# A change to a kernel

A Trainium2 kernel in raw Bass. Each change is traced through the code before it is run; then its result is given, and at the end why.

## The inputs

From the reference program:

~~~python
kernel_name = 'mk_flamingo_gated_d1_seqx_r4_d6c0cb'
~~~

The reference program's inputs, by name, type and shape:

~~~text
x: float32 [8, 256, 256]
ctx_1024: float32 [8, 120, 256]
mask_Bx1xS2_bk0: bool [8, 1, 120]
g_xattn: float32 [1]
g_ffn: float32 [1]
L0_xattn_W_out: float32 [256, 256]
L0_xattn_scale: float32 []
L0_xattn_log_C: float32 []
L0_ffn_W_gate: float32 [256, 8]
L0_ffn_W_in: float32 [8, 256, 1024]
L0_ffn_b_in: float32 [8, 1024]
L0_ffn_W_out: float32 [8, 1024, 256]
L0_ffn_b_out: float32 [8, 256]
~~~

## The kernel

This version passes the check below. Parts that the changes do not touch are left out, as marked.

~~~python
from contextlib import ExitStack
import concourse.bass as bass
from concourse import mybir
def flamingo_layer(nc, x, keys_dram, vals_dram, mask_cols, scalars, wo_t, w_gate, w_in, b_in,
                   w_out, b_out, out):
    f32 = mybir.dt.float32
    f32r = mybir.dt.float32r
    bf16 = mybir.dt.bfloat16
    i32 = mybir.dt.int32
    u32 = mybir.dt.uint32
    u8 = mybir.dt.uint8
    ALU = mybir.AluOpType
    ACT = mybir.ActivationFunctionType
    AX = mybir.AxisListType
    P = 128
    B, S, D = x.shape
    NK = vals_dram.shape[1]
    H = 16
    DH = D // H
    DC = D // P
    ST = S // P
    NT = B * ST
    TOK = B * S
    E = w_gate.shape[1]
    F = w_in.shape[2]
    FC = F // P
    TOPK = 2
    PARTS = ((0, 0), (0, 1), (1, 0))
    EPS = 1e-5
    MASKED = -1e30
    EXP_ROOM = 80.0
    ROWS = 32
    RG = P // ROWS
    PH = ROWS // DH
    GH = 4
    NG = H // GH
    SLOT = 256
    SS = SLOT // P
    MAXT = TOPK * TOK // SLOT + E
    PAY = D + 4
    NB = TOK // SLOT
    NPAIR = E // 2
    NC = 4
    CAP = TOK + SLOT
    NC = 4
    LOADS = [(0, ST), (ST, 2 * ST), (2 * ST, NT // 2), (NT // 2, NT)]
    HP = FC // 2
    slots_dram = nc.dram_tensor("slot_rows", (E * CAP, PAY), f32, kind="Internal").ap()
    sums_dram = nc.dram_tensor("sum_rows", (TOK + SLOT, D), f32, kind="Internal").ap()
    with ExitStack() as stack:
        first_half = stack.enter_context(ExitStack())
        def sb(name, shape, dt=f32, until=stack):
            return until.enter_context(nc.sbuf_tensor(name, shape, dt))
        def sem(name):
            return stack.enter_context(nc.semaphore(name))
        def pair_of(make):
            return [make(0), make(1)]
# ... lines 58 to 60 left out
        scal2 = sb("scal2", [P, 4])
# ... lines 62 to 64 left out
        wg_sb = sb("wg_sb", [P, DC, E])
        xn = sb("xn", [P, ST, D])
        bn1 = sb("bn1", [P, ST, 6])
        mv1 = sb("mv1", [P, ST, 2])
        ve1 = sb("ve1", [P, ST])
        rstd1 = sb("rstd1", [P, ST])
# ... lines 71 to 73 left out
        rstd2 = sb("rstd2", [P, ST])
        minus_half = sb("minus_half", [P, ST])
        pay = pair_of(lambda i: sb(f"pay{i}", [P, ST, PAY]))
        lg = sb("lg", [P, ST, E])
        top_v = sb("top_v", [P, ST, 8])
        top_i = sb("top_i", [P, ST, 8], u32)
        idx = sb("idx", [P, TOPK, ST])
        gap = sb("gap", [P, ST])
        egap = sb("egap", [P, ST])
        den = sb("den", [P, ST])
        onehot = sb("onehot", [P, TOPK, ST, E])
        member = sb("member", [P, ST, E], bf16)
        base = sb("base", [P, ST, E])
# ... lines 87 to 91 left out
        tri = sb("tri", [P, P], bf16)
        all_ones = sb("all_ones", [P, P], bf16)
        tok_id = sb("tok_id", [P, NT])
# ... lines 95 to 103 left out
        TOTAL = 2 * E - 1
# ... lines 105 to 119 left out
        probs = sb("probs", [NK, 2, H, S], until=first_half)
        keys_raw = sb("keys_raw", [P, B, DC * PH, NK], until=first_half)
        keys = pair_of(lambda i: sb(f"keys{i}", [P, 2, DC * PH, NK], f32r, until=first_half))
        vals = sb("vals", [NK, B, H, ROWS], until=first_half)
        ones_pad = sb("ones_pad", [NK, PH, ROWS], until=first_half)
        q_t = pair_of(lambda i: sb(f"q_t{i}", [P, 2, DC, S], f32r, until=first_half))
        inv_sum = sb("inv_sum", [P, DC, S], until=first_half)
        att_t = sb("att_t", [P, DC, S], until=first_half)
        xn2_t = sb("xn2_t", [P, DC, S], until=first_half)
        wo_sb = sb("wo_sb", [P, DC, D], until=first_half)
# ... lines 130 to 137 left out
        bank = stack.enter_context(nc.psum_tensor("bank", [P, 8, 512], f32))
        SC = bank[:, 0:4, :]
        TQ = bank[:, 4, :]
        AT = bank[:, 5, :]
        AV = bank[:, 6, :]
        SV = bank[:, 7, :]
        HB = [bank[:, i, :] for i in range(HP)]
        XT = bank[:, 4, :]
        YB = [bank[:, 6 + s, :] for s in range(SS)]
        def sems(*names):
            return [sem(n) for n in names]
        x_in = [sem(f"x_in{c}") for c in range(len(LOADS))]
# ... lines 150 to 152 left out
        khi_done, klo_done, ones_done = sems("khi_done", "klo_done", "ones_done")
        ident_done, consts_done, pool_step, base_ready, pad_done = sems(
            "ident_done", "consts_done", "pool_step", "base_ready", "pad_done")
        scal_done, c_done, shift_done = sems("scal_done", "c_done", "shift_done")
        bn1_done, mv1_done, ve1_done, rstd1_done, xn_done, tq_done, q_high, q_low = sems(
            "bn1_done", "mv1_done", "ve1_done", "rstd1_done", "xn_done", "tq_done", "q_high", "q_low")
        sc_done, tanh_done, exp_done, av_done, inv_done, att_done = sems(
            "sc_done", "tanh_done", "exp_done", "av_done", "inv_done", "att_done")
        proj_done, x2_done, bn2_done, mv2_done, ve2_done, rstd2_done, xn2_done = sems(
            "proj_done", "x2_done", "bn2_done", "mv2_done", "ve2_done", "rstd2_done", "xn2_done")
        t2_done, xn2_t_done, gate_done, lg_done, topv_done, topi_done, gap_done, egap_done = sems(
            "t2_done", "xn2_t_done", "gate_done", "lg_done", "topv_done", "topi_done", "gap_done", "egap_done")
        idx_done, w_done = sems("idx_done", "w_done")
        onehot_done, member_done, rank_done, base_done, rank_read, pos_done, picked_done, den_done = sems(
            "onehot_done", "member_done", "rank_done", "base_done", "rank_read", "pos_done", "picked_done",
# ... lines 168 to 185 left out
        def value(eng, v):
            return eng.to_reg(v)
        def later(b, n):
            return type(b) is not int or b >= n
        def end_with_pad(eng, e, done):
            row = eng.value_load(plan[0:1, 2 * E + e:2 * E + e + 1], min_val=e * CAP, max_val=e * CAP + TOK)
            eng.dma_start(slots_dram[bass.ds(row, SLOT), :].rearrange("(s p) w -> p s w", p=P), pad[:, :, :]
                          ).then_inc(done, 16)
        def low_w_out_on(eng, e, i):
            eng.wait_ge(w_out_high, e + 1)
            eng.tensor_tensor(w_out_sb[i][:, 1, :, :], w_out_raw[i][:, :, :], w_out_sb[i][:, 0, :, :], ALU.subtract
                              ).then_inc(w_out_low, 1)
        block = stack.enter_context(nc.Block())
        @block.sync
        def _(sp):
            def load_x(c):
                t0, t1 = LOADS[c]
                sp.dma_start(x_all[:, t0:t1, :], x_view[:, t0:t1, :]).then_inc(x_in[c], 16)
            def load_keys(b):
                sp.dma_start(keys_raw[:, b, :, :], keys_dram[b]).then_inc(keys_in[b], 16)
            def load_vals(b):
                sp.dma_start(vals[:, b, :, :], vals_dram[b]).then_inc(vals_in[b], 16)
            load_x(0)
            load_keys(0)
# ... lines 210 to 233 left out
            def load_slots(e):
                first = sp.value_load(plan[0:1, bass.ds(e, 1)], min_val=0, max_val=MAXT)
                count = sp.value_load(plan[0:1, bass.ds(e + 3 * E, 1)], min_val=1, max_val=NB)
                with sp.Fori(0, count) as t:
                    sp.wait_ge(xs_free, first + t + 1)
                    sp.dma_start(xs[:, :, :], slots_view[e, t]).then_inc(xs_in, 16)
            def next_weights(e, i):
                sp.wait_ge(w_in_low, e + 1)
                sp.dma_start(w_in_raw[i][:, :, :], w_in_view[e + 2]).then_inc(w_in_in[i], 16)
                sp.wait_ge(w_out_low, e + 1)
                sp.dma_start(w_out_raw[i][:, :, :], w_out_view[e + 2]).then_inc(w_out_in[i], 16)
# ... lines 245 to 265 left out
        def _(pool):
            pool.memset(minus_half[:, :], -0.5).then_inc(pool_step, 1)
            pool.memset(ident[:, :], 0.0).then_inc(pool_step, 1)
            pool.wait_ge(pool_step, 2)
            pool.affine_select(out=ident[:, :], in_=ident[:, :], compare_op=ALU.not_equal, fill=1.0, base=0,
                               pattern=[[-1, P]], channel_multiplier=1).then_inc(ident_done, 1)
            pool.memset(ones_pad[:, :, :], 0.0).then_inc(pool_step, 1)
            pool.wait_ge(pool_step, 3)
            for p in range(PH):
                pool.memset(ones_pad[:, p, p * DH:(p + 1) * DH], 1.0).then_inc(ones_done, 1)
            def rstd(b, mv, ve, done_in, ve_done, r, done_out):
                pool.wait_ge(done_in, b + 1)
                pool.tensor_scalar(ve[:, :], mv[:, :, 1], EPS, None, ALU.add).then_inc(ve_done, 1)
                pool.wait_ge(ve_done, b + 1)
                pool.tensor_tensor(r[:, :], ve[:, :], minus_half[:, :], ALU.pow).then_inc(done_out, 1)
            def send(b):
                pool.wait_ge(slots_done, b + 1)
                for k in range(TOPK):
                    for s in range(ST):
                        pool.indirect_dma_start(
                            out=slots_dram,
                            out_offset=bass.IndirectOffsetOnAxis(ap=slot_i[b % 2][:, k, s:s + 1], axis=0),
                            in_=pay[b % 2][:, s, :], in_offset=None).then_inc(sent[b % 2], 16)
            def step(b):
                if 0 <= b - 1 < B:
                    rstd(b - 1, mv2, ve2, mv2_done, ve2_done, rstd2, rstd2_done)
                if b + 2 < B:
                    rstd(b + 2, mv1, ve1, mv1_done, ve1_done, rstd1, rstd1_done)
                if 0 <= b - 2:
                    send(b - 2)
            rstd(0, mv1, ve1, mv1_done, ve1_done, rstd1, rstd1_done)
            rstd(1, mv1, ve1, mv1_done, ve1_done, rstd1, rstd1_done)
            step(0)
            pool.memset(ones[:, :], 1.0).then_inc(pool_step, 1)
            pool.wait_ge(pool_step, 4)
            pool.tensor_copy(all_ones[:, :], ones[:, :])
            pool.affine_select(out=tri[:, :], in_=ones[:, :], compare_op=ALU.is_gt, fill=0.0, base=0,
                               pattern=[[1, P]], channel_multiplier=-1)
# ... lines 304 to 313 left out
            for s in range(SS):
                pool.iota(pad[:, s, D + 3:D + 4], [[0, 1]], base=TOK + s * P, channel_multiplier=1,
                          allow_small_or_imprecise_dtypes=True).then_inc(pad_done, 1)
            for b in range(2, B + 2):
                step(b)
# ... lines 319 to 321 left out
            def results(t):
                after = value(pool, t + 1)
                pool.wait_ge(plan_done, 1)
                pool.wait_ge(y_sb_done, after)
                for s in range(SS):
                    pool.indirect_dma_start(
                        out=sums_dram, out_offset=bass.IndirectOffsetOnAxis(ap=dest_i[:, s:s + 1], axis=0),
                        in_=y_sb[:, s, :], in_offset=None, compute_op=ALU.add).then_inc(y_sent, 16)
                pool.wait_ge(y_sent, t * (16 * SS) + 16 * SS)
                pool.nop().then_inc(y_free, 1)
            def expert(e, i, more=True):
                if more:
                    low_w_out_on(pool, e + 1, 1 - i)
                first = pool.value_load(plan[0:1, bass.ds(e, 1)], min_val=0, max_val=MAXT)
                end = pool.value_load(plan[0:1, bass.ds(e + E, 1)], min_val=1, max_val=MAXT)
                with pool.Fori(first, end) as t:
                    results(t)
# ... lines 339 to 344 left out
        def _(act):
            act.dma_start(scal[:, :], scalars.partition_broadcast(P)).then_inc(scal_in, 16)
            act.dma_start(mask_u8[:, :], mask_cols).then_inc(mask_in, 16)
            act.wait_ge(scal_in, 16)
            act.activation(scal2[:, 2:4], scal[:, 2:4], ACT.Tanh).then_inc(scal_done, 1)
            act.activation(scal2[:, 0:1], scal[:, 0:1], ACT.Copy, scale=float(DH) ** -0.5
                           ).then_inc(scal_done, 1)
            act.activation(scal2[:, 1:2], scal[:, 1:2], ACT.Exp).then_inc(c_done, 1)
            act.wait_ge(scal_done, 2)
            act.wait_ge(c_done, 1)
            def queries(b):
                act.wait_ge(tq_done, b + 1)
                if b >= 2:
                    act.wait_ge(sc_done, (b - 1) * NG)
                act.activation(q_t[b % 2][:, 0, :, :], TQ.rearrange("p (c q) -> p c q", c=DC), ACT.Copy
                               ).then_inc(q_high, 1)
            def bounded(b, g):
                if g == 0 and b >= 2:
                    act.wait_ge(av_done, 2 * (b - 1))
                act.wait_ge(sc_done, b * NG + (g + 1))
                act.activation(probs[:, b % 2, g * GH:(g + 1) * GH, :],
                               SC[0:NK, 2 * (g % 2):2 * (g % 2) + 2, :].rearrange("k r (h q) -> k (r h) q", q=S),
                               ACT.Tanh, scale=scal2[0:NK, 0:1]).then_inc(tanh_done, 1)
            def weigh(b, half):
                if b == 0 and half == 0:
                    act.wait_ge(shift_done, 3)
                act.wait_ge(tanh_done, b * NG + (2 * half + 2))
                both = probs[:, b % 2, 2 * half * GH:(2 * half + 2) * GH, :]
                act.activation(both, both, ACT.Exp, bias=key_bias[:, b:b + 1], scale=scal2[0:NK, 1:2]
                               ).then_inc(exp_done, 1)
            def choice(b):
                act.wait_ge(gap_done, b + 1)
                act.activation(egap[:, :], gap[:, :], ACT.Exp).then_inc(egap_done, 1)
            def xn2_turned(b):
                act.wait_ge(t2_done, b + 1)
                if b >= 1:
                    act.wait_ge(gate_done, b)
                act.activation(xn2_t[:, :, :], TQ.rearrange("p (c q) -> p c q", c=DC), ACT.Copy
                               ).then_inc(xn2_t_done, 1)
            def step(b):
                if b < B:
                    bounded(b, 0)
                    bounded(b, 1)
                if b + 1 < B:
                    queries(b + 1)
                if b < B:
                    weigh(b, 0)
                    bounded(b, 2)
                    bounded(b, 3)
                    weigh(b, 1)
                if 0 <= b - 2:
                    choice(b - 2)
                if 0 <= b - 1 < B:
                    xn2_turned(b - 1)
            act.dma_start(wo_sb[:, :, :], wo_t.rearrange("(c p) f -> p c f", p=P)).then_inc(wo_in, 16)
            act.dma_start(wg_sb[:, :, :], w_gate.rearrange("(c p) e -> p c e", p=P)).then_inc(wg_in, 16)
            queries(0)
            step(0)
# ... lines 403 to 415 left out
            def expert(e, i):
                first = act.value_load(plan[0:1, bass.ds(e, 1)], min_val=0, max_val=MAXT)
                end = act.value_load(plan[0:1, bass.ds(e + E, 1)], min_val=1, max_val=MAXT)
                act.wait_ge(b_in_done, e + 1)
                with act.Fori(first, end) as t:
                    for m in range(0, FC, 2):
                        act.wait_ge(h_done, t * HP + (m // 2 + 1))
                        for out, done in ((hid_parts[:, 0], gelu_high), (hid, gelu_full)):
                            for k in range(2):
                                ins = act.activation(out[:, m + k, :], HB[m // 2][:, k * SLOT:(k + 1) * SLOT],
                                                     ACT.Gelu, bias=b_in_now[i][:, m + k:m + k + 1])
                            ins.then_inc(done, 1)
# ... lines 428 to 436 left out
        def _(dve):
            def rows(b, s):
                return x_all[:, b * ST + s, :]
            def stats(b, bn, mv, bnd, mvd):
                for s in range(ST):
                    ins = dve.bn_stats(bn[:, s, :], rows(b, s))
                ins.then_inc(bnd, 1)
                dve.wait_ge(bnd, b + 1)
                for s in range(ST):
                    ins = dve.bn_aggr(mv[:, s, :], bn[:, s, :])
                ins.then_inc(mvd, 1)
            def stats1(b):
                stats(b, bn1, mv1, bn1_done, mv1_done)
            def norm1(b):
                dve.wait_ge(rstd1_done, b + 1)
                if b >= 1:
                    dve.wait_ge(tq_done, b)
                for s in range(ST):
                    ins = dve.tensor_scalar(xn[:, s, :], rows(b, s), mv1[:, s, 0:1], rstd1[:, s:s + 1],
                                            ALU.subtract, ALU.mult)
                ins.then_inc(xn_done, 1)
            def split_keys(b):
                if b >= 2:
                    dve.wait_ge(sc_done, (b - 1) * NG)
                dve.wait_ge(keys_in[b], 16)
                dve.tensor_copy(keys[b % 2][:, 0, :, :], keys_raw[:, b, :, :]).then_inc(khi_done, 1)
                dve.wait_ge(khi_done, b + 1)
                dve.tensor_tensor(keys[b % 2][:, 1, :, :], keys_raw[:, b, :, :], keys[b % 2][:, 0, :, :], ALU.subtract
                                  ).then_inc(klo_done, 1)
            def low_query(b):
                dve.wait_ge(q_high, b + 1)
                dve.tensor_tensor(q_t[b % 2][:, 1, :, :], TQ.rearrange("p (c q) -> p c q", c=DC), q_t[b % 2][:, 0, :, :],
                                  ALU.subtract).then_inc(q_low, 1)
            def attend(b):
                dve.wait_ge(av_done, 2 * b + 2)
                dve.reciprocal(inv_sum[:, :, :], SV.rearrange("p (c q) -> p c q", c=DC)).then_inc(inv_done, 1)
                dve.wait_ge(inv_done, b + 1)
                if b >= 1:
                    dve.wait_ge(proj_done, b)
                dve.tensor_tensor(att_t[:, :, :], AV.rearrange("p (c q) -> p c q", c=DC), inv_sum[:, :, :], ALU.mult
                                  ).then_inc(att_done, 1)
            def residual(b):
                dve.wait_ge(proj_done, b + 1)
                both = x_all[:, b * ST:(b + 1) * ST, :]
                dve.scalar_tensor_tensor(both, AT.rearrange("p (s d) -> p s d", s=ST), scal2[:, 2:3], both,
                                         ALU.mult, ALU.add).then_inc(x2_done, 1)
                dve.wait_ge(x2_done, b + 1)
                stats(b, bn2, mv2, bn2_done, mv2_done)
            def norm2(b):
                if b >= 2:
                    dve.wait_ge(sent[b % 2], (b // 2) * (16 * TOPK * ST))
                dve.wait_ge(rstd2_done, b + 1)
                for s in range(ST):
                    ins = dve.tensor_scalar(pay[b % 2][:, s, 0:D], rows(b, s), mv2[:, s, 0:1], rstd2[:, s:s + 1],
                                            ALU.subtract, ALU.mult)
                ins.then_inc(xn2_done, 1)
            def choose(b):
                dve.wait_ge(gate_done, b + 1)
                dve.tensor_copy(lg[:, :, :], AT[:, 0:ST * E].rearrange("p (s e) -> p s e", s=ST)).then_inc(lg_done, 1)
                after = b + 1
                dve.wait_ge(lg_done, after)
                for s in range(ST):
                    ins = dve.max(top_v[:, s, :], lg[:, s, :])
                ins.then_inc(topv_done, 1)
                dve.wait_ge(topv_done, after)
                for s in range(ST):
                    ins = dve.max_index(top_i[:, s, :], top_v[:, s, :], lg[:, s, :])
                ins.then_inc(topi_done, 1)
                dve.tensor_tensor(gap[:, :], top_v[:, :, 1], top_v[:, :, 0], ALU.subtract).then_inc(gap_done, 1)
                dve.wait_ge(topi_done, after)
                dve.tensor_copy(idx[:, :, :].rearrange("p k s -> p s k"), top_i[:, :, 0:TOPK]).then_inc(idx_done, 1)
                dve.wait_ge(idx_done, after)
                dve.tensor_tensor(onehot[:, :, :, :].rearrange("p k s e -> p (k s) e"),
                                  idx[:, :, :].rearrange("p k s -> p (k s)").unsqueeze(2).to_broadcast([P, TOPK * ST, E]),
                                  e_iota[:, :, :], ALU.is_equal).then_inc(onehot_done, 1)
                dve.wait_ge(onehot_done, after)
                dve.tensor_tensor(member[:, :, :], onehot[:, 0, :, :], onehot[:, 1, :, :], ALU.add
                                  ).then_inc(member_done, 1)
            def slots(b):
                i = b % 2
                dve.wait_ge(egap_done, b + 1)
                dve.tensor_scalar(den[:, :], egap[:, :], 1.0, None, ALU.add).then_inc(den_done, 1)
                after = b + 1
                dve.wait_ge(rank_done, after)
                in_tile = AT[:, 0:ST * E].rearrange("p (s e) -> p s e", s=ST)
                of_tile = AT[:, ST * E:2 * ST * E].rearrange("p (s e) -> p s e", s=ST)
                dve.tensor_tensor(base[:, 1, :], base[:, 0, :], of_tile[:, 0, :], ALU.add).then_inc(base_done, 1)
                dve.wait_ge(den_done, 2 * b + 1)
                dve.reciprocal(den[:, :], den[:, :]).then_inc(den_done, 1)
                dve.wait_ge(base_done, b + 1)
                dve.tensor_tensor(pos[:, :, :], in_tile, base[:, :, :], ALU.add).then_inc(pos_done, 1)
                dve.wait_ge(den_done, 2 * b + 2)
                dve.tensor_scalar(pay[i][:, :, D], den[:, :], scal2[:, 3:4], None, ALU.mult).then_inc(w_done, 1)
                dve.wait_ge(pos_done, after)
                dve.tensor_tensor(base[:, 0, :], base[:, 1, :], of_tile[:, 1, :], ALU.add).then_inc(rank_read, 1)
                dve.tensor_tensor(picked[:, :, :, :].rearrange("p k s e -> p k (s e)"),
                                  onehot[:, :, :, :].rearrange("p k s e -> p k (s e)"),
                                  pos[:, :, :].rearrange("p s e -> p (s e)").unsqueeze(1).to_broadcast([P, TOPK, ST * E]),
                                  ALU.mult).then_inc(picked_done, 1)
                dve.wait_ge(w_done, after)
                dve.tensor_tensor(pay[i][:, :, D + 1], pay[i][:, :, D], egap[:, :], ALU.mult)
                dve.wait_ge(picked_done, after)
                dve.tensor_reduce(slot_f[:, :, :].rearrange("p k s -> p (k s)"),
                                  picked[:, :, :, :].rearrange("p k s e -> p (k s) e"), axis=AX.X, op=ALU.add
                                  ).then_inc(slot_done, 1)
                dve.tensor_copy(pay[i][:, :, D + 2], idx[:, 0, :])
                dve.tensor_copy(pay[i][:, :, D + 3], tok_id[:, b * ST:(b + 1) * ST])
                dve.wait_ge(slot_done, after)
                dve.tensor_copy(slot_i[i][:, :, :], slot_f[:, :, :]).then_inc(slots_done, 1)
            def b_in_of(e, i):
                dve.tensor_copy(b_in_now[i][:, :], b_in_sb[:, bass.ds(e, 1), :].squeeze(1)).then_inc(b_in_done, 1)
            def split_weights(e, i, n):
                dve.wait_ge(w_out_in[i], n * 16 + 16)
                dve.tensor_copy(w_out_sb[i][:, 0, :, :], w_out_raw[i][:, :, :]).then_inc(w_out_high, 1)
                dve.wait_ge(w_in_in[i], n * 16 + 16)
                dve.tensor_copy(w_in_sb[i][:, 0, :, :], w_in_raw[i][:, :, :]).then_inc(w_in_high, 1)
                dve.wait_ge(w_in_high, e + 1)
                dve.tensor_tensor(w_in_sb[i][:, 1, :, :], w_in_raw[i][:, :, :], w_in_sb[i][:, 0, :, :],
                                  ALU.subtract).then_inc(w_in_low, 1)
            dve.wait_ge(x_in[0], 16)
            stats1(0)
            norm1(0)
            split_keys(0)
            dve.wait_ge(x_in[1], 16)
            stats1(1)
            low_query(0)
# ... lines 563 to 566 left out
            dve.wait_ge(shift_done, 1)
            dve.tensor_scalar(shift[:, :], shift[:, :], 0.0, None, ALU.min).then_inc(shift_done, 1)
            dve.wait_ge(shift_done, 2)
            dve.wait_ge(mask_in, 16)
            dve.tensor_scalar(key_bias[:, :], mask_u8[:, :], MASKED, shift[0:NK, :], ALU.mult, ALU.add
                              ).then_inc(shift_done, 1)
            dve.memset(tail[:, :, :], 0.0).then_inc(xs_free, 1)
            dve.memset(wgt[:, :], 0.0).then_inc(yb_read, 1)
            def step(b):
                if 0 <= b - 1 < B:
                    attend(b - 1)
                if b + 1 < B:
                    split_keys(b + 1)
                    low_query(b + 1)
                if 0 <= b - 1 < B:
                    residual(b - 1)
                if b + 2 < B:
                    stats1(b + 2)
                if 0 <= b - 1 < B:
                    norm2(b - 1)
                if 0 <= b - 2:
                    choose(b - 2)
                if b + 2 < B:
                    norm1(b + 2)
                if 0 <= b - 2:
                    slots(b - 2)
            dve.wait_ge(x_in[2], 16)
            step(0)
            dve.wait_ge(scal_done, 2)
            step(1)
            dve.wait_ge(x_in[3], 16)
            dve.wait_ge(consts_done, 1)
            for b in range(2, B + 2):
                step(b)
            count = [0]
            def link(ins):
                count[0] += 1
                ins.then_inc(route_step, 1)
                dve.wait_ge(route_step, count[0])
            dve.wait_ge(rank_read, B)
            link(dve.tensor_tensor(filled[:, :], base[:, 0, :], first_row[:, :], ALU.subtract))
            link(dve.tensor_tensor(more[:, :, :], filled[:, :].unsqueeze(2).to_broadcast([P, E, NB]),
# ... lines 609 to 619 left out
            def turned(t):
                dve.wait_ge(tx_done, t + 1)
                turned_x = XT.rearrange("p (c q) -> p c q", c=DC)
                dve.tensor_copy(xs_t[:, 0, :, :], turned_x).then_inc(xs_high, 1)
                dve.wait_ge(xs_high, t + 1)
                dve.tensor_tensor(xs_t[:, 1, :, :], turned_x, xs_t[:, 0, :, :], ALU.subtract).then_inc(xs_t_done, 1)
            def keep_tail(t):
                if later(t, 1):
                    dve.wait_ge(meta_step, 5 * t)
                dve.tensor_copy(tail[:, :, :], xs[:, :, D:PAY]).then_inc(xs_free, 1)
            def meta(e, t):
                dve.wait_ge(xs_free, t + 2)
                dve.tensor_scalar(second[:, :], tail[:, :, 2], e_iota[:, 0, bass.ds(e, 1)], None, ALU.not_equal
                                  ).then_inc(meta_step, 1)
                dve.tensor_tensor(wdiff[:, :], tail[:, :, 1], tail[:, :, 0], ALU.subtract).then_inc(meta_step, 1)
                dve.wait_ge(meta_step, 5 * t + 2)
                dve.tensor_tensor(wdiff[:, :], wdiff[:, :], second[:, :], ALU.mult).then_inc(meta_step, 1)
                dve.tensor_copy(dest_f[:, :], tail[:, :, 3]).then_inc(meta_step, 1)
                dve.wait_ge(meta_step, 5 * t + 4)
                dve.tensor_tensor(wgt[:, :], wdiff[:, :], tail[:, :, 0], ALU.add).then_inc(meta_step, 1)
            def expert(e, i, n, more=True):
                first = dve.value_load(plan[0:1, bass.ds(e, 1)], min_val=0, max_val=MAXT)
                end = dve.value_load(plan[0:1, bass.ds(e + E, 1)], min_val=1, max_val=MAXT)
# ... lines 643 to 674 left out
        def _(pe):
            def turn(dst, src):
                for s in range(ST):
                    for c in range(DC):
                        ins = pe.transpose(dst[:, c * S + s * P:c * S + (s + 1) * P], src[:, s, c * P:(c + 1) * P],
                                           ident[:, :])
                return ins
            def turn_queries(b):
                pe.wait_ge(xn_done, b + 1)
                if b >= 3:
                    pe.wait_ge(xn2_t_done, b - 2)
                elif b >= 1:
                    pe.wait_ge(q_low, b)
                turn(TQ, xn).then_inc(tq_done, 1)
            def scores(b, g):
                if g == 0:
                    pe.wait_ge(klo_done, b + 1)
                    pe.wait_ge(q_low, b + 1)
                if b * NG + g >= 2:
                    pe.wait_ge(tanh_done, b * NG + g - 1)
                k, q, c = keys[b % 2], q_t[b % 2], g // 2
                for p in range(PH):
                    for k_part, q_part in PARTS:
                        for r in range(2):
                            rows = slice((2 * (g % 2) + r) * ROWS, (2 * (g % 2) + r + 1) * ROWS)
                            ins = pe.matmul(SC[0:NK, 2 * (g % 2) + r, p * S:(p + 1) * S],
                                            k[rows, k_part, c * PH + p, :], q[rows, q_part, c, :],
                                            start=((k_part, q_part) == PARTS[0]), stop=((k_part, q_part) == PARTS[-1]))
                ins.then_inc(sc_done, 1)
            def values(b, c):
                pe.wait_ge(exp_done, 2 * b + (c + 1))
                if c == 0:
                    pe.wait_ge(vals_in[b], 16)
                    pe.wait_ge(ones_done, PH)
                    if b >= 1:
                        pe.wait_ge(att_done, b)
                for p in range(PH):
                    for out, of in ((AV, vals[:, b, :, :]), (SV, None)):
                        for r in range(RG):
                            h = (c * RG + r) * PH + p
                            ins = pe.matmul(out[r * ROWS:(r + 1) * ROWS, c * S:(c + 1) * S],
                                            ones_pad[:, p, :] if of is None else of[:, h, :],
                                            probs[:, b % 2, h, :], start=(p == 0), stop=(p == PH - 1))
                ins.then_inc(av_done, 1)
            def project(b):
                pe.wait_ge(att_done, b + 1)
                if b >= 2:
                    pe.wait_ge(rank_read, b - 1)
                for s in range(ST):
                    for c in range(DC):
                        ins = pe.matmul(AT[:, s * D:(s + 1) * D], att_t[:, c, s * P:(s + 1) * P], wo_sb[:, c, :],
                                        start=(c == 0), stop=(c == DC - 1))
                ins.then_inc(proj_done, 1)
            def turn_xn2(b):
                pe.wait_ge(xn2_done, b + 1)
                pe.wait_ge(q_low, min(b + 3, B))
                if b >= 1:
                    pe.wait_ge(xn2_t_done, b)
                turn(TQ, pay[b % 2]).then_inc(t2_done, 1)
            def gate(b):
                pe.wait_ge(xn2_t_done, b + 1)
                pe.wait_ge(x2_done, min(b + 2, B))
                if b >= 1:
                    pe.wait_ge(rank_read, b)
                for s in range(ST):
                    for c in range(DC):
                        ins = pe.matmul(AT[:, s * E:(s + 1) * E], xn2_t[:, c, s * P:(s + 1) * P], wg_sb[:, c, :],
                                        start=(c == 0), stop=(c == DC - 1))
                ins.then_inc(gate_done, 1)
            def rank(b):
                pe.wait_ge(member_done, b + 1)
                flat = member[:, :, :].rearrange("p s e -> p (s e)")
                pe.matmul(AT[:, 0:ST * E], tri[:, :], flat, start=True, stop=True)
                pe.matmul(AT[:, ST * E:2 * ST * E], all_ones[:, :], flat, start=True, stop=True).then_inc(rank_done, 1)
            def step(b):
                if b + 1 < B:
                    turn_queries(b + 1)
                if b < B:
                    scores(b, 2)
                if 0 <= b - 1 < B:
                    project(b - 1)
                if b < B:
                    scores(b, 3)
                    values(b, 0)
                if 0 <= b - 2:
                    gate(b - 2)
                if b + 1 < B:
                    scores(b + 1, 0)
                    scores(b + 1, 1)
                if 0 <= b - 1 < B:
                    turn_xn2(b - 1)
                if b < B:
                    values(b, 1)
                if 0 <= b - 2:
                    rank(b - 2)
            pe.wait_ge(ident_done, 1)
            turn_queries(0)
            scores(0, 0)
# ... lines 773 to 780 left out
            def turn_slots(t):
                pe.wait_ge(xs_in, (t + 1) * 16)
                turn(XT, xs).then_inc(tx_done, 1)
            def expert(e, i):
# ... lines 785 to 787 left out
                pe.wait_ge(plan_done, 1)
                pe.wait_ge(w_in_low, after)
                pe.wait_ge(w_out_low, after)
                with pe.Fori(first, end) as t:
                    pe.wait_ge(xs_t_done, t + 1)
# ... lines 793 to 822 left out
_OUT = (8, 256, 256)
def kernel(**inputs):
# ... lines 825 to 837 left out
    vals = np.zeros((b, nk, h // ph, ph, ph, dh), ctx.dtype)
# ... lines 839 to 855 left out
    aps = {n: nc.dram_tensor(n, v.shape, mybir.dt.from_np(v.dtype), kind="ExternalInput").ap()
           for n, v in laid_out.items()}
    out = nc.dram_tensor("out", _OUT, mybir.dt.float32, kind="ExternalOutput").ap()
# ... lines 859 to 862 left out
~~~

## The check

Each version is built for the chip and then run in the instruction-level simulator with its race detector on. The run must end, and the outputs must be finite and agree with the reference within bounds. A version can fail by a data race, a semaphore race, a deadlock, NaN or inf, wrong values, a read of memory that it has not written, or a refusal by the build. The simulator fills memory that was never written with NaN and refuses most reads of bytes that still belong to an earlier tile.

## Change 1, to the kernel above

~~~diff
--- before.py
+++ after.py
@@ -32,6 +32,7 @@
     ROWS = 32
     RG = P // ROWS
     PH = ROWS // DH
+    SUMS = DC * PH * ST
     GH = 4
     NG = H // GH
     SLOT = 256
@@ -74,7 +75,6 @@
         rstd2 = sb("rstd2", [P, ST])
         minus_half = sb("minus_half", [P, ST])
         pay = pair_of(lambda i: sb(f"pay{i}", [P, ST, PAY]))
-        lg = sb("lg", [P, ST, E])
         top_v = sb("top_v", [P, ST, 8])
         top_i = sb("top_i", [P, ST, 8], u32)
         idx = sb("idx", [P, TOPK, ST])
@@ -121,9 +121,10 @@
         keys_raw = sb("keys_raw", [P, B, DC * PH, NK], until=first_half)
         keys = pair_of(lambda i: sb(f"keys{i}", [P, 2, DC * PH, NK], f32r, until=first_half))
         vals = sb("vals", [NK, B, H, ROWS], until=first_half)
-        ones_pad = sb("ones_pad", [NK, PH, ROWS], until=first_half)
+        ones_pad = sb("ones_pad", [NK, SUMS, ROWS], until=first_half)
+        sel = sb("sel", [P, DC, ST, P], until=first_half)
         q_t = pair_of(lambda i: sb(f"q_t{i}", [P, 2, DC, S], f32r, until=first_half))
-        inv_sum = sb("inv_sum", [P, DC, S], until=first_half)
+        inv_sum = sb("inv_sum", [P, P], until=first_half)
         att_t = sb("att_t", [P, DC, S], until=first_half)
         xn2_t = sb("xn2_t", [P, DC, S], until=first_half)
         wo_sb = sb("wo_sb", [P, DC, D], until=first_half)
@@ -140,7 +141,9 @@
         TQ = bank[:, 4, :]
         AT = bank[:, 5, :]
         AV = bank[:, 6, :]
-        SV = bank[:, 7, :]
+        SV = bank[:, 7, 0:P]
+        GT = bank[:, 7, P:P + ST * E].rearrange("p (s e) -> p s e", s=ST)
+        RK = bank[:, 7, P + ST * E:P + 3 * ST * E]
         HB = [bank[:, i, :] for i in range(HP)]
         XT = bank[:, 4, :]
         YB = [bank[:, 6 + s, :] for s in range(SS)]
@@ -156,12 +159,13 @@
         scal_done, c_done, shift_done = sems("scal_done", "c_done", "shift_done")
         bn1_done, mv1_done, ve1_done, rstd1_done, xn_done, tq_done, q_high, q_low = sems(
             "bn1_done", "mv1_done", "ve1_done", "rstd1_done", "xn_done", "tq_done", "q_high", "q_low")
-        sc_done, tanh_done, exp_done, av_done, inv_done, att_done = sems(
-            "sc_done", "tanh_done", "exp_done", "av_done", "inv_done", "att_done")
+        sc_done, tanh_done, exp_done, sums_done, av_done, inv_done, rb_done, att_done = sems(
+            "sc_done", "tanh_done", "exp_done", "sums_done", "av_done", "inv_done", "rb_done", "att_done")
+        sel_done, pay_done, av_kept = sems("sel_done", "pay_done", "av_kept")
         proj_done, x2_done, bn2_done, mv2_done, ve2_done, rstd2_done, xn2_done = sems(
             "proj_done", "x2_done", "bn2_done", "mv2_done", "ve2_done", "rstd2_done", "xn2_done")
-        t2_done, xn2_t_done, gate_done, lg_done, topv_done, topi_done, gap_done, egap_done = sems(
-            "t2_done", "xn2_t_done", "gate_done", "lg_done", "topv_done", "topi_done", "gap_done", "egap_done")
+        t2_done, xn2_t_done, gate_done, topv_done, topi_done, gap_done, egap_done = sems(
+            "t2_done", "xn2_t_done", "gate_done", "topv_done", "topi_done", "gap_done", "egap_done")
         idx_done, w_done = sems("idx_done", "w_done")
         onehot_done, member_done, rank_done, base_done, rank_read, pos_done, picked_done, den_done = sems(
             "onehot_done", "member_done", "rank_done", "base_done", "rank_read", "pos_done", "picked_done",
@@ -271,14 +275,22 @@
                                pattern=[[-1, P]], channel_multiplier=1).then_inc(ident_done, 1)
             pool.memset(ones_pad[:, :, :], 0.0).then_inc(pool_step, 1)
             pool.wait_ge(pool_step, 3)
-            for p in range(PH):
-                pool.memset(ones_pad[:, p, p * DH:(p + 1) * DH], 1.0).then_inc(ones_done, 1)
+            for v in range(SUMS):
+                pool.memset(ones_pad[:, v, :].rearrange("k (m w) -> k m w", w=SUMS)[:, :, v], 1.0).then_inc(ones_done, 1)
             def rstd(b, mv, ve, done_in, ve_done, r, done_out):
                 pool.wait_ge(done_in, b + 1)
                 pool.tensor_scalar(ve[:, :], mv[:, :, 1], EPS, None, ALU.add).then_inc(ve_done, 1)
                 pool.wait_ge(ve_done, b + 1)
                 pool.tensor_tensor(r[:, :], ve[:, :], minus_half[:, :], ALU.pow).then_inc(done_out, 1)
             def send(b):
+                i = b % 2
+                pool.wait_ge(den_done, 2 * b + 2)
+                pool.tensor_scalar(pay[i][:, :, D], den[:, :], scal2[:, 3:4], None, ALU.mult).then_inc(w_done, 1)
+                pool.tensor_copy(pay[i][:, :, D + 2], idx[:, 0, :])
+                pool.tensor_copy(pay[i][:, :, D + 3], tok_id[:, b * ST:(b + 1) * ST])
+                pool.wait_ge(w_done, b + 1)
+                pool.tensor_tensor(pay[i][:, :, D + 1], pay[i][:, :, D], egap[:, :], ALU.mult).then_inc(pay_done, 1)
+                pool.wait_ge(pay_done, b + 1)
                 pool.wait_ge(slots_done, b + 1)
                 for k in range(TOPK):
                     for s in range(ST):
@@ -289,15 +301,24 @@
             def step(b):
                 if 0 <= b - 1 < B:
                     rstd(b - 1, mv2, ve2, mv2_done, ve2_done, rstd2, rstd2_done)
-                if b + 2 < B:
-                    rstd(b + 2, mv1, ve1, mv1_done, ve1_done, rstd1, rstd1_done)
                 if 0 <= b - 2:
                     send(b - 2)
+                if b + 3 < B:
+                    rstd(b + 3, mv1, ve1, mv1_done, ve1_done, rstd1, rstd1_done)
             rstd(0, mv1, ve1, mv1_done, ve1_done, rstd1, rstd1_done)
             rstd(1, mv1, ve1, mv1_done, ve1_done, rstd1, rstd1_done)
+            pool.memset(sel[:, :, :, :], 0.0).then_inc(pool_step, 1)
+            pool.wait_ge(pool_step, 4)
+            for c in range(DC):
+                for s in range(ST):
+                    part = sel[:, c, s, :].rearrange("k (r p d) -> k r p d", r=RG, p=PH)
+                    pool.affine_select(out=part, in_=part, compare_op=ALU.not_equal, fill=1.0,
+                                       base=-(c * PH * ST + s), pattern=[[-ROWS, RG], [-ST, PH], [0, DH]],
+                                       channel_multiplier=1).then_inc(sel_done, 1)
+            rstd(2, mv1, ve1, mv1_done, ve1_done, rstd1, rstd1_done)
             step(0)
             pool.memset(ones[:, :], 1.0).then_inc(pool_step, 1)
-            pool.wait_ge(pool_step, 4)
+            pool.wait_ge(pool_step, 5)
             pool.tensor_copy(all_ones[:, :], ones[:, :])
             pool.affine_select(out=tri[:, :], in_=ones[:, :], compare_op=ALU.is_gt, fill=0.0, base=0,
                                pattern=[[1, P]], channel_multiplier=-1)
@@ -358,6 +379,11 @@
                     act.wait_ge(sc_done, (b - 1) * NG)
                 act.activation(q_t[b % 2][:, 0, :, :], TQ.rearrange("p (c q) -> p c q", c=DC), ACT.Copy
                                ).then_inc(q_high, 1)
+            def keep_values(b):
+                act.wait_ge(av_done, 2 * b + 2)
+                if b >= 1:
+                    act.wait_ge(proj_done, b)
+                act.activation(att_t[:, :, :], AV.rearrange("p (c q) -> p c q", c=DC), ACT.Copy).then_inc(av_kept, 1)
             def bounded(b, g):
                 if g == 0 and b >= 2:
                     act.wait_ge(av_done, 2 * (b - 1))
@@ -374,6 +400,8 @@
                                ).then_inc(exp_done, 1)
             def choice(b):
                 act.wait_ge(gap_done, b + 1)
+                if b >= 1:
+                    act.wait_ge(pay_done, b)
                 act.activation(egap[:, :], gap[:, :], ACT.Exp).then_inc(egap_done, 1)
             def xn2_turned(b):
                 act.wait_ge(t2_done, b + 1)
@@ -387,13 +415,16 @@
                     bounded(b, 1)
                 if b + 1 < B:
                     queries(b + 1)
+                if 0 <= b - 1 < B:
+                    keep_values(b - 1)
                 if b < B:
                     weigh(b, 0)
                     bounded(b, 2)
+                if 0 <= b - 2:
+                    choice(b - 2)
+                if b < B:
                     bounded(b, 3)
                     weigh(b, 1)
-                if 0 <= b - 2:
-                    choice(b - 2)
                 if 0 <= b - 1 < B:
                     xn2_turned(b - 1)
             act.dma_start(wo_sb[:, :, :], wo_t.rearrange("(c p) f -> p c f", p=P)).then_inc(wo_in, 16)
@@ -467,13 +498,15 @@
                 dve.wait_ge(q_high, b + 1)
                 dve.tensor_tensor(q_t[b % 2][:, 1, :, :], TQ.rearrange("p (c q) -> p c q", c=DC), q_t[b % 2][:, 0, :, :],
                                   ALU.subtract).then_inc(q_low, 1)
+            def invert(b):
+                dve.wait_ge(sums_done, b + 1)
+                if b >= 1:
+                    dve.wait_ge(rb_done, b)
+                dve.reciprocal(inv_sum[:, :], SV).then_inc(inv_done, 1)
             def attend(b):
-                dve.wait_ge(av_done, 2 * b + 2)
-                dve.reciprocal(inv_sum[:, :, :], SV.rearrange("p (c q) -> p c q", c=DC)).then_inc(inv_done, 1)
-                dve.wait_ge(inv_done, b + 1)
-                if b >= 1:
-                    dve.wait_ge(proj_done, b)
-                dve.tensor_tensor(att_t[:, :, :], AV.rearrange("p (c q) -> p c q", c=DC), inv_sum[:, :, :], ALU.mult
+                dve.wait_ge(av_kept, b + 1)
+                dve.wait_ge(rb_done, b + 1)
+                dve.tensor_tensor(att_t[:, :, :], att_t[:, :, :], AT.rearrange("p (c q) -> p c q", c=DC), ALU.mult
                                   ).then_inc(att_done, 1)
             def residual(b):
                 dve.wait_ge(proj_done, b + 1)
@@ -492,18 +525,20 @@
                 ins.then_inc(xn2_done, 1)
             def choose(b):
                 dve.wait_ge(gate_done, b + 1)
-                dve.tensor_copy(lg[:, :, :], AT[:, 0:ST * E].rearrange("p (s e) -> p s e", s=ST)).then_inc(lg_done, 1)
                 after = b + 1
-                dve.wait_ge(lg_done, after)
                 for s in range(ST):
-                    ins = dve.max(top_v[:, s, :], lg[:, s, :])
+                    ins = dve.max(top_v[:, s, :], GT[:, s, :])
                 ins.then_inc(topv_done, 1)
                 dve.wait_ge(topv_done, after)
                 for s in range(ST):
-                    ins = dve.max_index(top_i[:, s, :], top_v[:, s, :], lg[:, s, :])
+                    ins = dve.max_index(top_i[:, s, :], top_v[:, s, :], GT[:, s, :])
                 ins.then_inc(topi_done, 1)
+                if b >= 1:
+                    dve.wait_ge(egap_done, b)
                 dve.tensor_tensor(gap[:, :], top_v[:, :, 1], top_v[:, :, 0], ALU.subtract).then_inc(gap_done, 1)
                 dve.wait_ge(topi_done, after)
+                if b >= 1:
+                    dve.wait_ge(pay_done, b)
                 dve.tensor_copy(idx[:, :, :].rearrange("p k s -> p s k"), top_i[:, :, 0:TOPK]).then_inc(idx_done, 1)
                 dve.wait_ge(idx_done, after)
                 dve.tensor_tensor(onehot[:, :, :, :].rearrange("p k s e -> p (k s) e"),
@@ -518,29 +553,23 @@
                 dve.tensor_scalar(den[:, :], egap[:, :], 1.0, None, ALU.add).then_inc(den_done, 1)
                 after = b + 1
                 dve.wait_ge(rank_done, after)
-                in_tile = AT[:, 0:ST * E].rearrange("p (s e) -> p s e", s=ST)
-                of_tile = AT[:, ST * E:2 * ST * E].rearrange("p (s e) -> p s e", s=ST)
+                in_tile = RK[:, 0:ST * E].rearrange("p (s e) -> p s e", s=ST)
+                of_tile = RK[:, ST * E:2 * ST * E].rearrange("p (s e) -> p s e", s=ST)
                 dve.tensor_tensor(base[:, 1, :], base[:, 0, :], of_tile[:, 0, :], ALU.add).then_inc(base_done, 1)
                 dve.wait_ge(den_done, 2 * b + 1)
                 dve.reciprocal(den[:, :], den[:, :]).then_inc(den_done, 1)
                 dve.wait_ge(base_done, b + 1)
                 dve.tensor_tensor(pos[:, :, :], in_tile, base[:, :, :], ALU.add).then_inc(pos_done, 1)
-                dve.wait_ge(den_done, 2 * b + 2)
-                dve.tensor_scalar(pay[i][:, :, D], den[:, :], scal2[:, 3:4], None, ALU.mult).then_inc(w_done, 1)
                 dve.wait_ge(pos_done, after)
                 dve.tensor_tensor(base[:, 0, :], base[:, 1, :], of_tile[:, 1, :], ALU.add).then_inc(rank_read, 1)
                 dve.tensor_tensor(picked[:, :, :, :].rearrange("p k s e -> p k (s e)"),
                                   onehot[:, :, :, :].rearrange("p k s e -> p k (s e)"),
                                   pos[:, :, :].rearrange("p s e -> p (s e)").unsqueeze(1).to_broadcast([P, TOPK, ST * E]),
                                   ALU.mult).then_inc(picked_done, 1)
-                dve.wait_ge(w_done, after)
-                dve.tensor_tensor(pay[i][:, :, D + 1], pay[i][:, :, D], egap[:, :], ALU.mult)
                 dve.wait_ge(picked_done, after)
                 dve.tensor_reduce(slot_f[:, :, :].rearrange("p k s -> p (k s)"),
                                   picked[:, :, :, :].rearrange("p k s e -> p (k s) e"), axis=AX.X, op=ALU.add
                                   ).then_inc(slot_done, 1)
-                dve.tensor_copy(pay[i][:, :, D + 2], idx[:, 0, :])
-                dve.tensor_copy(pay[i][:, :, D + 3], tok_id[:, b * ST:(b + 1) * ST])
                 dve.wait_ge(slot_done, after)
                 dve.tensor_copy(slot_i[i][:, :, :], slot_f[:, :, :]).then_inc(slots_done, 1)
             def b_in_of(e, i):
@@ -572,29 +601,32 @@
                               ).then_inc(shift_done, 1)
             dve.memset(tail[:, :, :], 0.0).then_inc(xs_free, 1)
             dve.memset(wgt[:, :], 0.0).then_inc(yb_read, 1)
+            dve.wait_ge(x_in[2], 16)
+            stats1(2)
             def step(b):
                 if 0 <= b - 1 < B:
-                    attend(b - 1)
+                    invert(b - 1)
                 if b + 1 < B:
                     split_keys(b + 1)
                     low_query(b + 1)
                 if 0 <= b - 1 < B:
-                    residual(b - 1)
-                if b + 2 < B:
-                    stats1(b + 2)
-                if 0 <= b - 1 < B:
-                    norm2(b - 1)
+                    attend(b - 1)
                 if 0 <= b - 2:
                     choose(b - 2)
                 if b + 2 < B:
                     norm1(b + 2)
+                if 0 <= b - 1 < B:
+                    residual(b - 1)
                 if 0 <= b - 2:
                     slots(b - 2)
-            dve.wait_ge(x_in[2], 16)
+                if 0 <= b - 1 < B:
+                    norm2(b - 1)
+                if b + 3 < B:
+                    stats1(b + 3)
             step(0)
             dve.wait_ge(scal_done, 2)
+            dve.wait_ge(x_in[3], 16)
             step(1)
-            dve.wait_ge(x_in[3], 16)
             dve.wait_ge(consts_done, 1)
             for b in range(2, B + 2):
                 step(b)
@@ -705,21 +737,39 @@
                 pe.wait_ge(exp_done, 2 * b + (c + 1))
                 if c == 0:
                     pe.wait_ge(vals_in[b], 16)
-                    pe.wait_ge(ones_done, PH)
+                    pe.wait_ge(ones_done, SUMS)
                     if b >= 1:
-                        pe.wait_ge(att_done, b)
+                        pe.wait_ge(inv_done, b)
                 for p in range(PH):
-                    for out, of in ((AV, vals[:, b, :, :]), (SV, None)):
+                    for s in range(ST):
                         for r in range(RG):
                             h = (c * RG + r) * PH + p
-                            ins = pe.matmul(out[r * ROWS:(r + 1) * ROWS, c * S:(c + 1) * S],
-                                            ones_pad[:, p, :] if of is None else of[:, h, :],
-                                            probs[:, b % 2, h, :], start=(p == 0), stop=(p == PH - 1))
+                            v = (c * PH + p) * ST + s
+                            ins = pe.matmul(SV[r * ROWS:(r + 1) * ROWS, :], ones_pad[:, v, :],
+                                            probs[:, b % 2, h, s * P:(s + 1) * P], start=(v == 0), stop=(v == SUMS - 1))
+                if c == DC - 1:
+                    ins.then_inc(sums_done, 1)
+                if c == 0 and b >= 1:
+                    pe.wait_ge(av_kept, b)
+                for p in range(PH):
+                    for r in range(RG):
+                        h = (c * RG + r) * PH + p
+                        ins = pe.matmul(AV[r * ROWS:(r + 1) * ROWS, c * S:(c + 1) * S], vals[:, b, h, :],
+                                        probs[:, b % 2, h, :], start=(p == 0), stop=(p == PH - 1))
                 ins.then_inc(av_done, 1)
+            def spread(b):
+                pe.wait_ge(inv_done, b + 1)
+                if b == 0:
+                    pe.wait_ge(sel_done, DC * ST)
+                if b >= 1:
+                    pe.wait_ge(x2_done, b)
+                for c in range(DC):
+                    for s in range(ST):
+                        ins = pe.matmul(AT[:, c * S + s * P:c * S + (s + 1) * P], sel[:, c, s, :], inv_sum[:, :],
+                                        start=True, stop=True)
+                ins.then_inc(rb_done, 1)
             def project(b):
                 pe.wait_ge(att_done, b + 1)
-                if b >= 2:
-                    pe.wait_ge(rank_read, b - 1)
                 for s in range(ST):
                     for c in range(DC):
                         ins = pe.matmul(AT[:, s * D:(s + 1) * D], att_t[:, c, s * P:(s + 1) * P], wo_sb[:, c, :],
@@ -733,31 +783,37 @@
                 turn(TQ, pay[b % 2]).then_inc(t2_done, 1)
             def gate(b):
                 pe.wait_ge(xn2_t_done, b + 1)
-                pe.wait_ge(x2_done, min(b + 2, B))
-                if b >= 1:
-                    pe.wait_ge(rank_read, b)
+                if b >= 1:
+                    pe.wait_ge(topi_done, b)
                 for s in range(ST):
                     for c in range(DC):
-                        ins = pe.matmul(AT[:, s * E:(s + 1) * E], xn2_t[:, c, s * P:(s + 1) * P], wg_sb[:, c, :],
+                        ins = pe.matmul(GT[:, s, :], xn2_t[:, c, s * P:(s + 1) * P], wg_sb[:, c, :],
                                         start=(c == 0), stop=(c == DC - 1))
                 ins.then_inc(gate_done, 1)
             def rank(b):
                 pe.wait_ge(member_done, b + 1)
+                if b >= 1:
+                    pe.wait_ge(rank_read, b)
                 flat = member[:, :, :].rearrange("p s e -> p (s e)")
-                pe.matmul(AT[:, 0:ST * E], tri[:, :], flat, start=True, stop=True)
-                pe.matmul(AT[:, ST * E:2 * ST * E], all_ones[:, :], flat, start=True, stop=True).then_inc(rank_done, 1)
+                pe.matmul(RK[:, 0:ST * E], tri[:, :], flat, start=True, stop=True)
+                pe.matmul(RK[:, ST * E:2 * ST * E], all_ones[:, :], flat, start=True, stop=True).then_inc(rank_done, 1)
             def step(b):
                 if b + 1 < B:
                     turn_queries(b + 1)
                 if b < B:
                     scores(b, 2)
                 if 0 <= b - 1 < B:
-                    project(b - 1)
+                    spread(b - 1)
+                if 0 <= b - 2:
+                    gate(b - 2)
                 if b < B:
                     scores(b, 3)
+                if 0 <= b - 1 < B:
+                    project(b - 1)
+                if 0 <= b - 2:
+                    rank(b - 2)
+                if b < B:
                     values(b, 0)
-                if 0 <= b - 2:
-                    gate(b - 2)
                 if b + 1 < B:
                     scores(b + 1, 0)
                     scores(b + 1, 1)
@@ -765,8 +821,6 @@
                     turn_xn2(b - 1)
                 if b < B:
                     values(b, 1)
-                if 0 <= b - 2:
-                    rank(b - 2)
             pe.wait_ge(ident_done, 1)
             turn_queries(0)
             scores(0, 0)
~~~

### Trace

1. Hunks in order.
 - `SUMS = DC * PH * ST` = 2·2·2 = 8. `lg` is dropped.
 - `ones_pad` grows to [NK, 8, 32], `sel` [P, 2, 2, 128] is new, `inv_sum` shrinks to [P, 128].
 - Bank 7 is split: `SV` columns 0–127, `GT` from 128 (2E columns), `RK` after it (4E columns).
 - New semaphores `sums_done`, `rb_done`, `sel_done`, `pay_done`, `av_kept`; `lg_done` goes.
 - Pool: new ones pattern, `sel` built, payload columns D..D+3 written in `send`, `rstd` for x moved one batch earlier.
 - ACT: `keep_values` copies `AV` to `att_t`; `choice` moves earlier and waits on `pay_done`.
 - DVE: `invert` and `attend` split; `choose` reads `GT`, `slots` reads `RK`; step order changed.
 - PE: sums and values in separate loops, `spread` added, `gate` and `rank` moved into bank 7, several waits removed.

2. Sums arithmetic. `ones_pad[:, v, :]` viewed as (m w), w=8, has ones at columns m·8+v. Row r·32+m·8+v of `SV` therefore gets the key sum of head (c·4+r)·2+p for query half s, v=(c·2+p)·2+s. Each of the eight matmuls adds zero to the other rows, and every row is positive, so `reciprocal` is finite. `sel` puts 1.0 where k = 32r+2p+4c+s, column r·32+p·16+d, which selects row m=0 of the right v. `spread` then fills `AT[:, c*S+s*P ...]`, matching the layout of `att_t`. Values agree.

3. Does a `start` elsewhere in bank 7 break the `SV` group, open from v=0 in `values(b,0)` to v=7 in `values(b,1)`? The Trainium skill's PSUM page says a `first_mm` clears bits over the whole bank in the quadrants it writes. Between the halves PE issues the `AV` matmuls (bank 6), `scores(b+1,0/1)` (banks 0–3) and `turn_xn2(b-1)` (bank 4). `gate` and `rank` precede `values(b,0)` in `step`. The group stays whole.

4. Operand and space checks. `max` and `max_index` take one PSUM input (`GT`), with `top_v` in SBUF. `attend` has one PSUM input, `AT`. The new Pool instructions touch SBUF only. SBUF growth is `sel` 2 KiB plus 768 bytes of `ones_pad` less 1.5 KiB of `inv_sum` and `lg`: small.

5. Pool payload. `send(b)` waits `den_done` 2b+2; DVE issues that after `idx_done` and after `norm2(b)`, which waited on `sent`. So `idx`, `den`, `egap` and the free `pay[i]` are covered. Overwrites: `choice(b)` waits `pay_done` b, `choose(b)` waits it before `idx`, and the new `den` follows `egap_done`, hence `pay_done`. `scal2` is ready through the ACT chain behind `egap_done`. All buffers close.

6. Deadlock, middle trip b=3. PE: `scores(3,2)`, then `spread(2)` needs `inv_done` 3 from DVE's first instruction of step 3. `gate(1)` needs `xn2_t_done` 2 from the previous step. DVE `attend(2)` needs `av_kept` 3, which ACT gives before `weigh(3,0)`. `choose(1)` gives gap to `choice(1)`, which precedes `bounded(3,3)`, but PE reaches `scores(3,3)` after `gate(1)`. `norm1(5)` needs `rstd1_done` 6 from the tail of Pool step 2. `rank(1)` needs `member_done` 2, then `slots(1)`, then `norm2(2)`. No cycle. First trips: `stats1(2)` precedes `step(0)`, so `rstd(2)` is fed; `stats1(4)` in step 1 follows the `x_in[3]` wait. The unseen lines 563–566 are assumed to hold `norm1(1)`.

7. Banks 5 and 6. `spread(b)` waits `x2_done` b, so `residual(b-1)` has read `AT`; `project(b)` waits `att_done`. `AV` of b waits `av_kept` b, and `keep_values` waits `proj_done` before rewriting `att_t`. These close.

8. Bank 7, DVE reads against later PE writes.
 - `invert(b-1)` reads `SV`; the next bank 7 writer is `gate(b-2)`, behind `spread(b-1)`'s `inv_done` wait. At step B+1, `gate(7)` is behind `xn2_t_done` 8, which follows `norm2(7)`. Closed.
 - `choose(b-2)` reads `GT`; the next writer, `rank(b-2)`, waits `member_done` b-1, which follows `topi_done`. Closed.
 - `slots(b-3)` reads `RK`; `gate(b-2)` follows `norm2(b-2)`, issued after `slots(b-3)` in the same DVE step. Closed.

9. One pair remains: `slots(b-2)` reads `RK` after `rank_done`, and the next PE bank 7 write is `values(b,0)`, directly after `rank(b-2)`. Which wait holds it until those reads end? Take b=3. `values(3,0)` waits `exp_done` 7, `vals_in[3]`, `ones_done` 8 and `inv_done` 3.
 - `exp_done` 7 is `weigh(3,0)` on ACT, placed before `choice(1)`; its predecessors `bounded(3,1)`, `queries(4)` and `keep_values(2)` do not involve `slots(1)`.
 - `inv_done` 3 is the first DVE instruction of step 3, before `slots(1)`.
 - `rank(1)` is the producer that releases `slots(1)`; its own `rank_read` wait is for 1, the previous batch.
 So the matmuls into `SV[r*ROWS:(r+1)*ROWS, :]` (bank 7, columns 0–127, all four quadrants) are unordered with `of_tile[:, 0, :]`, `in_tile` and `of_tile[:, 1, :]` read from bank 7 by DVE.

10. The columns are disjoint, so is that harmless? The same page states that a TensorE write and a VectorE read in one bank and quadrant collide even at disjoint columns, and that guarding must be by bank and quadrant, not by address. Formerly ranks lived in bank 5 and the next `AT` writer waited on `rank_read`: `project` had `rank_read, b - 1` and `gate` had `rank_read, b`. The split removed both, and `values` received no such wait. The overlap is also likely in time: `exp_done` is normally early, so PE runs the 16 sum matmuls straight after `rank`, just as `slots` begins its RK chain. It arises from b=2 (`rank(0)` then `values(2,0)`) to b=7.

11. The second half, `values(b,1)`, is behind `turn_xn2(b-1)`'s `xn2_done` wait, hence after `slots(b-2)`; only the first half is exposed.

12. Ranking: arithmetic, waits and buffers otherwise hold, and no deadlock was found. The forecast is a PSUM bank conflict in bank 7 between `values(b,0)` sums on PE and `slots(b-2)` reads on DVE, first at b=2. The residual doubt is whether the detector counts disjoint columns of one bank.

Verdict before the run: it fails with a data race (chance of passing: 25 in 100).

### Result

The version failed with a data race.

~~~text
PsumBankConflict: PSUM bank conflict (core 0): DVE READ(bank) and the earlier PE WRITE(bank) both use PSUM bank 7, partitions 0-31, and nothing orders them: the earlier instruction is PE instruction #295 and engine DVE is only synchronized with PE instructions through #282.
Prior Instruction I-2650 :  PE Matmult out=[dt.float32@bank_set+3584:[[4096, 32], [1, 128]]] in=[dt.float32@probs_set+384:[[8192, 120], [1, 128]], dt.float32@ones_pad_set+96:[[256, 120], [1, 32]]] start_tensor_calc=False stop_tensor_calc=False tile_size=(128, 32) tile_position=(0, 0) 
Current Instruction I-1481 : DVE TensorTensor wait:S[rank_done]>=1 out=[dt.float32@base_set+8:[[16, 128], [1, 8]]] in=[dt.float32@base_set:[[16, 128], [1, 8]], dt.float32@bank_set+3744:[[4096, 128], [1, 8]]] op=AluOpType.add  update:S[base_done]++1
~~~

## Trying a fix

Step 9 found this. PE #295 writes `SV` (3584; `ones_pad` offset 96 is v=3) in `values(2, 0)`; the DVE add reads `of_tile[:, 0, :]` (3744) in `slots(0)`. `values` must wait for `rank_read` b-1, once `rank(b-2)` is issued.

~~~diff
--- before.py
+++ after.py
@@ -741,4 +741,6 @@
                     if b >= 1:
                         pe.wait_ge(inv_done, b)
+                    if b >= 2:
+                        pe.wait_ge(rank_read, b - 1)
                 for p in range(PH):
                     for s in range(ST):
~~~

`rank_read` b-1 comes with the last read of `RK`, and waits on `base_done` and `pos_done` put the other reads before it. The new risk is deadlock, but `slots(b-2)` needs only `gate(b-2)`, `project(b-1)`, `rank(b-2)` and `choice(b-2)`, all reachable before `values(b, 0)`. The second half follows in PE order. A fault in left-out lines, or one that this stop hid, remains possible. Chance of passing: 85 in 100.

The patched version passed the check.

The pass confirms that one wait orders the conflict and that no deadlock follows. The patched version was not run on a chip. The patch cures the fault and gives up overlap: the `AV` matmuls, in bank 6, also queue behind the wait. Issuing them before the new wait would keep that overlap; that order was not run. "needs only" is false: `slots(b-2)` also follows, among others, the `av_kept` wait in `attend(b-1)` and the `rstd1_done` wait in `norm1(b+2)`.

## Why change 1 failed

The rule is on the Trainium skill's PSUM page: different engines must be ordered per bank and quadrant, even at disjoint columns. Before the change ranks lay in bank 5 and the sums in bank 7, and the `rank_read` waits in `project` and `gate` guarded the ranks. The change put both in bank 7, and `values(b, 0)` got no wait for the `RK` reads of `slots(b-2)`. That page measured `PSUM_COLLISION` and wrong reads for such pairs, so on a chip the run could end with that error and wrong ranks when the accesses overlap in time.

The trace in hindsight. The forecast was right. Step 9 decided it, by listing every wait of `values(3,0)` ahead of its sum matmuls and finding none behind `slots(1)`; step 10 supplied the bank rule and placed the first case at b=2, which the message confirms: its `rank_done` wait for 1 is that of `slots(0)`, and its operands are those of a sum matmul of an even batch.

The failing run settles the doubt in step 12: the detector does count disjoint columns of one bank. That run stopped at the conflict. The patched version ran to the end, which bears out the finding in step 6 that the trips complete, though the left-out lines that it assumed to hold `norm1(1)` remain unseen.

To carry over. When a PSUM result is moved into a bank that already has another use, list the accesses to that bank by TensorE, VectorE and ScalarE, reads and writes alike. For each two by different engines that share a quadrant, whatever their columns, find what orders them.
